# A change to a kernel

A Trainium2 kernel in raw Bass. Each change is traced through the code before it is run; then its result is given, and at the end why.

## The inputs

The reference program's inputs, by name, type and shape:

~~~text
x: float32 [32, 128, 2048]
itok_B_1_7: int32 [32]
itok_B_1_14: int32 [32]
L0_cond_weight: float32 [2048, 2048]
L0_cond_bias: float32 [2048]
L0_cond_lora_a_weights: float32 [8, 16, 2048]
L0_cond_lora_b_weights: float32 [8, 2048, 16]
L0_cond_scaling_factors: float32 [8]
L1_cond_weight: float32 [16, 2048, 2048]
~~~

## The kernel

This version passes the check below.

~~~python
from contextlib import ExitStack
import concourse.bass as bass
from concourse import mybir
F32 = mybir.dt.float32
F32R = mybir.dt.float32r
I32 = mybir.dt.int32
ALU = mybir.AluOpType
P = 128
NB = 32
T = 16
HT = 8
G = 4
NG = 4
NQ = 8
NA = 8
RANK = 16
NW = 16
C1 = 4
NU = 8
K = 7
LORA_K = (2, 3, 5, 6)
NRAW = 8
NWS = 4
NOST = 4
LB0 = 3
MM = 0.2267
LEAD = 8.0
SAVE_AFTER = 5
def plan_blocks():
    blocks = []
    held = []
    for g in range(NG):
        for k in range(K):
            if k in (2, 5):
                blocks.append(("LA", g, 1 if k == 2 else 3))
            late = []
            for o in range(HT):
                blocks.append(("W", g, k, o))
                if held:
                    blocks += held
                    held = []
                if k == 6:
                    late.append(("LB", g, k, o))
                    if o:
                        blocks.append(late.pop(0))
            if k in (0, 4):
                blocks.append(("LA", g, 0 if k == 0 else 2))
            held += late
        for h in range(2):
            for kc in range(C1):
                for u in range(NU):
                    for j in range(3):
                        blocks.append(("S", g, h, kc, u, j))
                        if held:
                            blocks += held
                            held = []
    return blocks
COST = {"W": 24 * MM, "LA": 16 * MM, "LB": 0.24}
LORA_COST = 0.24
def raws_of(kind, index):
    if kind == "W":
        g, k, o = index
        if g and k in (1, 4, 5, 6):
            return [("scratch", k, o)]
        return [[("w0", o, 0)],
                [("w0", o, 0), ("w0", o + HT, 0), ("w0", o + HT, 1)],
                [("w0", o, 1)],
                [("w0", o + HT, 1)],
                [("w0", o + HT, 0), ("w0", o, 0)],
                [("scratch", 1, o), ("w0", o, 1)],
                [("w0", o + HT, 0), ("w0", o + HT, 1)]][k]
    if kind == "X":
        g, k, b = index
        b11, b21, b12, b22 = (("x", g, h, b, i) for h in range(2) for i in range(2))
        return [[b11],
                [b12, b22, b11],
                [b21],
                [("t2", g, b), b21],
                [b12, b22],
                [b22],
                [b11, b12]][k]
    if kind == "LA":
        g, i = index
        if i == 3:
            return [("a0", g, 1, 0), ("a0", g, 1, 1)]
        return [("a0", g, i // 2, i % 2)]
    if kind == "BS":
        return [("bt",) + index]
    if kind == "S":
        return [("w1",) + index]
    return []
def saved(kind, index):
    return (kind == "W" and index[0] == 0 and index[1] in (1, 4, 5, 6)) or (kind == "X" and index[1] == 1)
def pool_steps(kind, index):
    if kind == "W":
        g, k, o = index
        steps = []
        if g == 0:
            steps = {1: ["sub"], 4: ["sub"], 5: ["sub"], 6: ["add"]}.get(k, [])
        if k in (0, 3) or (g == 0 and k in (4, 6)):
            steps = steps + ["eye"]
        return steps
    if kind == "X":
        return {1: ["sub", "add"], 3: ["sub"], 4: ["sub"], 6: ["sub"]}.get(index[1], [])
    if kind == "LA":
        return {2: ["neg"], 3: ["add"]}.get(index[1], [])
    if kind == "S":
        g, h, kc, u, j = index
        return ["eye2"] if u // 2 == kc else []
    return []
def program(nc, xt, a0, w0, w1, bt, bias, row, col, seq, half, scal, eye, out):
    blocks = plan_blocks()
    at = {b: n for n, b in enumerate(blocks)}
    ts, te, now = [], [], 0.0
    for b in blocks:
        ts.append(now)
        now += COST[b[0]] if b[0] != "S" else (12 if b[5] == 0 else 6) * MM
        now += LORA_COST if b[0] == "W" and b[2] in (2, 3, 5) else 0.0
        te.append(now)
    slots = [b for b in blocks if b[0] in ("W", "LA", "S")]
    slot_of = {b: n for n, b in enumerate(slots)}
    def slot_done(n):
        b = slots[n]
        return at[b[:5] + (2,)] if b[0] == "S" and b[5] == 1 else at[b]
    def half_of(g, k):
        return (g + k) % 2
    def unit_of(g, s):
        return (HT * ((g + 1) % 2) if s < HT else HT * (g % 2)) + s % HT
    def half_done(g, k):
        if k >= 2:
            return at["LA", g, (k - 2) // 2] if k in (2, 6) else at["W", g, k - 2, HT - 1]
        if g == 0:
            return None
        return at["S", g - 1, 1, C1 - 1, 3 if k == 0 else NU - 1, 2]
    def y_done(g, h, u):
        if h == 1:
            return at["S", g, 0, C1 - 1, u, 2]
        return at["W", g, 6 if u >= 4 else 5, HT - 1]
    splits = []
    for n, b in enumerate(slots):
        free = te[slot_done(n - NWS)] if n >= NWS else -100.0 + n
        splits.append((max(free + 0.2, ts[at[b]] - LEAD if n > 1 else -100), ts[at[b]], b[0], b[1:]))
    for g in range(NG):
        for k in range(K):
            n = half_done(g, k)
            need = ts[at["LA", g, 1 if k == 2 else 3] if k in (2, 5) else at["W", g, k, 0]]
            free = te[n] if n is not None else -42.0 + 42.0 * k
            for b in range(G):
                key = free + 0.3 + (need - free) * (b + 0.2) / 4.6
                splits.append((key, need, "X", (g, k, b)))
        for h in range(2):
            for u in range(NU):
                free, need = te[y_done(g, h, u)], ts[at["S", g, h, 0, u, 0]]
                if h == 1:
                    key = free + 3.0
                elif u < 4:
                    key = free + 4.0 + 9.0 * u
                else:
                    key = free + 1.5 + 3.0 * (u - 4)
                splits.append((key, need, "Y", (g, h, u)))
        for i, k in enumerate(LORA_K):
            for q in range(2):
                need = ts[at["W", g, k, 0]]
                splits.append((need - 16.0 + q, need, "BS", (g, i, q)))
    splits.sort()
    number = {(kind, *index): n for n, (_, _, kind, index) in enumerate(splits)}
    place, prior, landed, raws = [], [], [], {}
    owner = [None] * NRAW
    fills = [0] * NRAW
    saves, save_count = {}, [0] * NRAW
    pool_no, pool_total = {}, 0
    for n, (_, _, kind, index) in enumerate(splits):
        raws[n] = []
        for what in raws_of(kind, index):
            r = len(place)
            k = r % NRAW
            place.append(k)
            prior.append(owner[k])
            fills[k] += 16 * {"a0": G, "bt": 2}.get(what[0], 1)
            landed.append(fills[k])
            raws[n].append((r, what))
            owner[k] = r
        if saved(kind, index):
            save_count[raws[n][-1][0] % NRAW] += 16
            saves[n] = (raws[n][-1][0], save_count[raws[n][-1][0] % NRAW])
        for step, what in enumerate(pool_steps(kind, index)):
            pool_total += 1
            pool_no[n, step] = pool_total
    split_of = {}
    for n in raws:
        for i, (r, what) in enumerate(raws[n]):
            split_of[r] = (n, i, what)
    dadd_no = {number["W", 0, 1, o]: o + 1 for o in range(HT)}
    ev_no, count = {}, 0
    for g in range(NG):
        for k in range(1, K):
            for o in range(HT):
                for part in range(2 if k in (4, 6) else 1):
                    count += 1
                    ev_no[g, k, o, part] = count
    def out_no(g, h, kc, b):
        return ((g * 2 + h) * C1 + kc) * G + b
    with ExitStack() as ctx:
        def sb(name, shape, dt=F32):
            return ctx.enter_context(nc.sbuf_tensor(name, shape, dt))
        def sem(name):
            return ctx.enter_context(nc.semaphore(name))
        ops = sb("ops", [P, 2 * HT, 2, 512], F32R)
        cb = sb("cb", [P, 4, HT, 512])
        ws = sb("ws", [P, NWS, 2, 1024], F32R)
        raw = sb("raw", [P, NRAW, 1024])
        bs = sb("bs", [P, 2, 2, 1024], F32R)
        lows = sb("lows", [P, G * P], F32R)
        ost = sb("ost", [P, NOST, 512])
        eye_s = sb("eye_s", [P, P])
        bias_s = sb("bias_s", [P, T])
        sorted_f = sb("sorted_f", [P, 3, NB])
        order_i = sb("order_i", [1, 5, NB], I32)
        mask = sb("mask", [P, NB])
        part_s = sb("part_s", [P, NB])
        half_s = sb("half_s", [P, NB])
        scal_s = sb("scal_s", [P, NA])
        first = cb[:, 3].rearrange("p o n -> p (o n)")
        wide = first[0:NB, 0:3 * P].rearrange("p (k n) -> p k n", k=3)
        table = first[0:NB, 384:387]
        row_f, same = first[0:NB, 400:432], first[0:NB, 432:464]
        earlier, key = first[0:NB, 464:496], first[0:NB, 496:528]
        odd, base = first[0:NB, 528:560], first[0:NB, 560:592]
        put, ones = first[0:NB, 592:624], first[0:NB, 624:656]
        key_col, rank = first[0:NB, 656:657], first[0:NB, 658:659]
        odd_i = first[0:NB, 660:692].bitcast(I32)
        row_i, col_i = first[0:NB, 704:736].bitcast(I32), first[0:NB, 736:738].bitcast(I32)
        seq_s = first[0:NB, 768:768 + 4 * NB]
        places, index_row, below, diag = (seq_s[:, NB * i:NB * i + NB] for i in range(4))
        index_col = first[0:NB, 900:901]
        bank = [ctx.enter_context(nc.psum_tensor(f"acc{i}", [P, 512], F32)) for i in range(8)]
        acca = bank[7]
        s_const = sem("s_const")
        s_eye = sem("s_eye")
        s_ids = sem("s_ids")
        s_ones = sem("s_ones")
        s_key = sem("s_key")
        s_count = sem("s_count")
        s_put = sem("s_put")
        s_order = sem("s_order")
        s_mask = sem("s_mask")
        s_raw = [sem(f"s_raw{i}") for i in range(NRAW)]
        s_save = [sem(f"s_save{i}") for i in range(NRAW)]
        s_pool = sem("s_pool")
        s_dadd = sem("s_dadd")
        s_hi = sem("s_hi")
        s_lo = sem("s_lo")
        s_mm = sem("s_mm")
        s_ev0 = sem("s_ev0")
        s_v = sem("s_v")
        s_low = sem("s_low")
        s_ev1 = sem("s_ev1")
        s_out = [sem(f"s_out{i}") for i in range(NOST)]
        w0_sums = nc.dram_tensor("w0_sums", (4, HT, P, 1024), F32).ap()
        x_sums = nc.dram_tensor("x_sums", (NG, G, P, 1024), F32).ap()
        sum_of = {1: 0, 4: 1, 5: 2, 6: 3}
        def raw_tile(n, i):
            kind, index = splits[n][2:4]
            t = raw[:, place[raws[n][i][0]], :]
            if kind == "BS":
                return t[0:2 * RANK]
            return t[:, 0:512] if kind == "LA" else t
        def cube(g, h, u):
            return cb[:, 2 * h + u // 4, 2 * u % HT:2 * u % HT + 2, :]
        def bank_of(b):
            if b[0] in ("W", "LB"):
                _, g, k, o = b
                return bank[o % 4] if k == 6 else bank[4 + (HT * k + o) % 3]
            return None
        def l1_bank(h, kc, b):
            return bank[(0 if (h * C1 + kc) % 2 else 4) + b]
        scalar_tasks, vector_tasks, stores = [], [], []
        for n, (key_, _, kind, index) in enumerate(splits):
            scalar_tasks.append((key_, n, "hi", index))
            vector_tasks.append((key_ + 1.2, n, "lo", index))
            if n in dadd_no:
                vector_tasks.append((key_ - 0.5, n, "dadd", index))
        vector_tasks.append((10.0, 0, "mask", None))
        for g in range(NG):
            for i in range(2):
                vector_tasks.append((te[at["LA", g, 2 * i + 1]] + 0.2, 2 * g + i, "low", None))
            for o in range(HT):
                scalar_tasks.append((te[at["W", g, 0, o]] + 0.5, g * HT + o, "ev0", (g, 0, o, 0)))
                for k in range(1, K):
                    vector_tasks.append((te[at["W", g, k, o]] + 0.5, 0, "ev0", (g, k, o, 0)))
                    if k in (4, 6):
                        b = ("LB" if k == 6 else "W", g, k, o)
                        vector_tasks.append((te[at[b]] + 0.5, 1, "ev0", (g, k, o, 1)))
            for h in range(2):
                for kc in range(C1):
                    for b in range(G):
                        end = te[at["S", g, h, kc, NU - 1, max(0, b - 1)]]
                        i = out_no(g, h, kc, b)
                        scalar_tasks.append((end + 0.6, i, "ev1", (g, h, kc, b)))
                        stores.append((end + 3.0, i, (g, h, kc, b)))
        scalar_tasks.sort(key=lambda t: t[:2])
        vector_tasks.sort(key=lambda t: t[:2])
        stores.sort()
        def load_order(eng, what, q):
            top = (NB, NW, NA, 2)[what]
            lo, hi = (G * q, G * q + G) if what < 3 else (2 * q + 1, 2 * q + 2)
            _, values = nc.values_load_multi_w_load_instructions(
                order_i[0:1, what, lo:hi], engines=[eng.engine], min_val=0, max_val=top - 1)
            return values
        def load_flags(eng, what, top):
            _, values = nc.values_load_multi_w_load_instructions(
                order_i[0:1, what, 0:T], engines=[eng.engine], min_val=0, max_val=top)
            return values
        block = ctx.enter_context(nc.Block())
        @block.sync
        def _(eng):
            registers = {}
            def order(q, what):
                if (what, q) not in registers:
                    registers.pop((what, q - 4 if what == 0 else q - 2), None)
                    registers[what, q] = load_order(eng, what, q)
                return registers[what, q]
            eng.dma_start(row_i, row).then_inc(s_ids, 16)
            eng.dma_start(col_i, col).then_inc(s_ids, 16)
            eng.dma_start(first[0:NB, 768:768 + 4 * NB + 5], seq).then_inc(s_ids, 16)
            eng.dma_start(eye_s[:], eye).then_inc(s_eye, 16)
            def store(i, where):
                g, h, kc, b = where
                batch = order(2 * g + h, 0)[b]
                eng.wait_ge(s_ev1, i + 1)
                eng.dma_start(out[bass.ds(batch, 1), :, kc * 512:(kc + 1) * 512].rearrange("a p n -> (a p) n"),
                              ost[:, i % NOST, :]).then_inc(s_out[i % NOST], 16)
            def save(n):
                kind, index = splits[n][2:4]
                r, _ = saves[n]
                if n in dadd_no:
                    eng.wait_ge(s_dadd, dadd_no[n])
                else:
                    eng.wait_ge(s_pool, pool_no[n, len(pool_steps(kind, index)) - 1])
                dst = w0_sums[sum_of[index[1]], index[2]] if kind == "W" else x_sums[index[0], index[2]]
                eng.dma_start(dst, raw[:, place[r], :]).then_inc(s_save[place[r]], 16)
            stored, waiting, ordered = 0, [], False
            for r in range(len(place)):
                n, i, what = split_of[r]
                while waiting and raws[waiting[0]][-1][0] + SAVE_AFTER <= r:
                    save(waiting.pop(0))
                if prior[r] is not None:
                    m, j, _ = split_of[prior[r]]
                    while stored < len(stores) and stores[stored][0] <= splits[m][0]:
                        store(*stores[stored][1:])
                        stored += 1
                    kind, index = splits[m][2:4]
                    if j + 1 < len(raws[m]):
                        if m in dadd_no and j == 1:
                            eng.wait_ge(s_dadd, dadd_no[m])
                        else:
                            eng.wait_ge(s_pool, pool_no[m, j])
                    else:
                        eng.wait_ge(s_lo, m + 1)
                        if m in saves:
                            eng.wait_ge(s_save[place[r]], saves[m][1])
                if what[0] not in ("w0", "scratch", "t2") and not ordered:
                    ordered = True
                    eng.wait_ge(s_order, 4)
                dst, done = raw[:, place[r], :], s_raw[place[r]]
                if what[0] == "w0":
                    eng.dma_start(dst, w0[what[1], what[2]]).then_inc(done, 16)
                elif what[0] == "scratch":
                    eng.dma_start(dst, w0_sums[sum_of[what[1]], what[2]]).then_inc(done, 16)
                elif what[0] == "t2":
                    eng.dma_start(dst, x_sums[what[1], what[2]]).then_inc(done, 16)
                elif what[0] == "x":
                    _, g, h, b, ih = what
                    src = xt[bass.ds(order(2 * g + h, 0)[b], 1), ih].rearrange("a p n -> (a p) n")
                    eng.dma_start(dst, src).then_inc(done, 16)
                elif what[0] == "a0":
                    _, g, h, ih = what
                    for b in range(G):
                        src = a0[bass.ds(order(2 * g + h, 2)[b], 1), ih].rearrange("a p n -> (a p) n")
                        eng.dma_start(dst[:, P * b:P * b + P], src).then_inc(done, 16)
                elif what[0] == "bt":
                    _, g, k, q = what
                    h, oh = k // 2, k % 2
                    for b in range(2):
                        src = bt[bass.ds(order(2 * g + h, 2)[2 * q + b], 1), :, oh * 1024:(oh + 1) * 1024]
                        eng.dma_start(dst[RANK * b:RANK * (b + 1)], src.rearrange("a r n -> (a r) n"))\
                            .then_inc(done, 16)
                else:
                    _, g, h, kc, u, j = what
                    q = 2 * g + h
                    src = w1[bass.ds(order(q, 1)[j + (j > 0)], 1), kc, u].rearrange("a p n -> (a p) n")
                    cond = {"cond": order(q, 3)[0], "cond_hint": False} if j == 2 else {}
                    eng.dma_start(dst, src, **cond).then_inc(done, 16)
                if r == 3:
                    eng.dma_start(half_s[:], half).then_inc(s_const, 16)
                    eng.dma_start(scal_s[:], scal).then_inc(s_const, 16)
                    eng.dma_start(bias_s[:], bias).then_inc(s_const, 16)
                if n in saves and i + 1 == len(raws[n]):
                    waiting.append(n)
            for i in range(stored, len(stores)):
                store(*stores[i][1:])
            for k in range(NOST):
                eng.wait_ge(s_out[k], 16 * (NB * C1 // NOST))
        @block.gpsimd
        def _(eng):
            eng.memset(ones, 1.0).then_inc(s_ones, 1)
            eng.wait_ge(s_eye, 16)
            for n, (_, _, kind, index) in enumerate(splits):
                steps = pool_steps(kind, index)
                for i, step in enumerate(steps):
                    if step in ("sub", "add"):
                        for j in range(2):
                            if not (i and j == 0):
                                r = raws[n][i + j][0]
                                eng.wait_ge(s_raw[place[r]], landed[r])
                        if i:
                            eng.wait_ge(s_pool, pool_no[n, i - 1])
                        a, b = raw_tile(n, i), raw_tile(n, i + 1)
                        eng.tensor_tensor(b, b, a, ALU.subtract if step == "sub" else ALU.add).then_inc(s_pool, 1)
                        continue
                    r = raws[n][-1][0]
                    t = raw_tile(n, len(raws[n]) - 1)
                    if i:
                        eng.wait_ge(s_pool, pool_no[n, i - 1])
                    else:
                        eng.wait_ge(s_raw[place[r]], landed[r])
                    if step == "eye":
                        v = t[:, P * index[2]:P * index[2] + P]
                        eng.tensor_tensor(v, v, eye_s[:], ALU.add).then_inc(s_pool, 1)
                    elif step == "neg":
                        eng.tensor_scalar(t, t, -1.0, None, ALU.mult).then_inc(s_pool, 1)
                    else:
                        c = 2 * index[3] % 4
                        for s2 in range(2):
                            v = t[:, 512 * s2 + P * (c + s2):512 * s2 + P * (c + s2) + P]
                            ins = eng.tensor_tensor(v, v, eye_s[:], ALU.add)
                        ins.then_inc(s_pool, 1)
        def a_view(n):
            return ws[:, n % NWS, 0, :].rearrange("p (t n) -> p t n", t=HT)
        def split_views(n):
            kind, index = splits[n][2:4]
            if kind == "BS":
                g, i, q = index
                src, dst = raw_tile(n, 0), bs[:, i % 2, q, :]
                return [(src, dst[0:32]), (src, dst[32:64])], [(src, None, dst[96:128]), (src, dst[0:32], dst[64:96])]
            if kind == "Y":
                g, h, u = index
                k = unit_of(g, 2 * u)
                v, hi, lo = cube(g, h, u), ops[:, k:k + 2, 0, :], ops[:, k:k + 2, 1, :]
                return [(v, hi)], [(v, hi, lo)]
            t = raw_tile(n, len(raws[n]) - 1)
            if kind == "X":
                g, k, b = index
                i = HT * half_of(g, k)
                v = t.rearrange("p (t n) -> p t n", t=HT)
                hi, lo = (ops[:, i:i + HT, w, P * b:P * b + P] for w in range(2))
            elif kind == "LA":
                v = t.rearrange("p (b t r) -> p t b r", t=HT, r=RANK)
                dst = a_view(slot_of[(kind,) + index]).rearrange("p t (b r) -> p t b r", r=RANK)
                hi, lo = dst[:, :, 0:G], dst[:, :, G:2 * G]
            else:
                k = slot_of[(kind,) + index] % NWS
                v, hi, lo = t, ws[:, k, 0, :], ws[:, k, 1, :]
            return [(v, hi)], [(v, hi, lo)]
        @block.scalar
        def _(eng):
            for _, n, what, index in scalar_tasks:
                if what == "ev1":
                    g, h, kc, b = index
                    if n >= NOST:
                        eng.wait_ge(s_out[n % NOST], 16 * (n // NOST))
                    eng.wait_ge(s_mm, at["S", g, h, kc, NU - 1, max(0, b - 1)] + 1)
                    eng.copy(ost[:, n % NOST, :], l1_bank(h, kc, b)[:]).then_inc(s_ev1, 1)
                    continue
                if what == "ev0":
                    g, k, o, _ = index
                    if g:
                        eng.wait_ge(s_lo, number["Y", g - 1, 0, o // 2] + 1)
                    else:
                        eng.wait_ge(s_order, 4)
                    eng.wait_ge(s_mm, at["W", g, k, o] + 1)
                    eng.copy(cb[:, 0, o, :], bank_of(("W", g, k, o))[:]).then_inc(s_v, 1)
                    continue
                kind = splits[n][2]
                if n in dadd_no:
                    eng.wait_ge(s_dadd, dadd_no[n])
                elif pool_steps(kind, index):
                    eng.wait_ge(s_pool, pool_no[n, len(pool_steps(kind, index)) - 1])
                elif raws[n]:
                    r = raws[n][-1][0]
                    eng.wait_ge(s_raw[place[r]], landed[r])
                if kind in ("W", "LA", "S"):
                    m = slot_of[(kind,) + index]
                    if m >= NWS:
                        eng.wait_ge(s_mm, slot_done(m - NWS) + 1)
                elif kind == "X":
                    m = half_done(*index[:2])
                    if m is not None:
                        eng.wait_ge(s_mm, m + 1)
                elif kind == "Y":
                    g, h, u = index
                    eng.wait_ge(s_mm, y_done(g, h, u) + 1)
                    final = ((g, 2, 2 * u + 1, 0), (g, 4, 2 * u - HT + 1, 1),
                             (g, 6, 2 * u + 1, 0), (g, 6, 2 * u - HT + 1, 1))[2 * h + u // 4]
                    eng.wait_ge(s_ev0, ev_no[final])
                elif kind == "BS":
                    g, i, q = index
                    if i >= 2:
                        eng.wait_ge(s_mm, at["W", g, LORA_K[i - 2], HT - 1] + 1)
                    elif g:
                        eng.wait_ge(s_mm, at["LB" if i else "W", g - 1, LORA_K[i + 2], HT - 1] + 1)
                for src, hi in split_views(n)[0]:
                    ins = eng.copy(hi, src)
                ins.then_inc(s_hi, 1)
        @block.vector
        def _(eng):
            eng.wait_ge(s_ids, 48)
            eng.tensor_copy(row_f, row_i).then_inc(s_key, 1)
            eng.tensor_copy(table[:, 1:3], col_i).then_inc(s_key, 1)
            eng.tensor_copy(table[:, 0:1], index_col).then_inc(s_key, 1)
            eng.wait_ge(s_key, 3)
            eng.tensor_scalar(same, row_f, table[:, 1:2], None, ALU.is_equal).then_inc(s_key, 1)
            eng.scalar_tensor_tensor(out=base, in0=row_f, scalar=float(NB), in1=index_row,
                                     op0=ALU.mult, op1=ALU.add).then_inc(s_key, 1)
            eng.tensor_copy(wide, table.unsqueeze(2).to_broadcast([NB, 3, P])).then_inc(s_key, 1)
            eng.wait_ge(s_key, 4)
            eng.tensor_tensor(earlier, same, below, ALU.mult).then_inc(s_key, 1)
            eng.wait_ge(s_count, 1)
            counted = acca[0:NB, 0:2 * NB]
            eng.tensor_copy(odd_i, counted[:, NB:2 * NB]).then_inc(s_key, 1)
            eng.wait_ge(s_key, 8)
            eng.tensor_scalar(odd_i, odd_i, 1, None, ALU.bitwise_and).then_inc(s_key, 1)
            eng.tensor_copy(key, counted[:, NB:2 * NB]).then_inc(s_key, 1)
            eng.wait_ge(s_key, 10)
            eng.tensor_tensor(key, key, odd_i, ALU.subtract).then_inc(s_key, 1)
            eng.wait_ge(s_key, 11)
            eng.tensor_tensor(key, counted[:, 0:NB], key, ALU.subtract).then_inc(s_key, 1)
            eng.wait_ge(s_key, 12)
            eng.tensor_scalar(key, key, 1.5, -2048.0, ALU.is_gt, ALU.mult).then_inc(s_key, 1)
            eng.wait_ge(s_key, 13)
            eng.tensor_tensor(key, key, base, ALU.add).then_inc(s_key, 1)
            eng.wait_ge(s_key, 14)
            eng.tensor_tensor(odd, key, diag, ALU.mult).then_inc(s_key, 1)
            eng.wait_ge(s_key, 15)
            eng.tensor_reduce(key_col, odd, mybir.AxisListType.X, ALU.add).then_inc(s_key, 1)
            eng.wait_ge(s_key, 16)
            eng.tensor_scalar(same, key, key_col[:, 0:1], None, ALU.is_lt).then_inc(s_key, 1)
            eng.wait_ge(s_key, 17)
            eng.tensor_reduce(rank, same, mybir.AxisListType.X, ALU.add).then_inc(s_key, 1)
            eng.wait_ge(s_key, 18)
            eng.tensor_scalar(put, places, rank[:, 0:1], None, ALU.is_equal).then_inc(s_key, 1)
            eng.wait_ge(s_put, 1)
            eng.tensor_copy(sorted_f[:].rearrange("p k b -> p (k b)"), acca[:, 0:3 * NB]).then_inc(s_order, 1)
            eng.wait_ge(s_order, 1)
            eng.tensor_copy(order_i[:, 0:3, :], sorted_f[0:1]).then_inc(s_order, 1)
            pairs = sorted_f[0:1, 1, :].rearrange("p (q two) -> p q two", two=2)
            eng.tensor_tensor(order_i[:, 3, 0:T], pairs[:, :, 0], pairs[:, :, 1], ALU.not_equal)\
                .then_inc(s_order, 1)
            eng.wait_ge(s_order, 3)
            eng.tensor_scalar(order_i[:, 4, 0:T], order_i[:, 3, 0:T], -3.0, 3.0, ALU.mult, ALU.add)\
                .then_inc(s_order, 1)
            idsb_f = sorted_f[:, 2, :]
            for _, n, what, index in vector_tasks:
                if what == "mask":
                    eng.wait_ge(s_const, 48)
                    eng.tensor_scalar(mask[:], idsb_f, 0.0, scal_s[:, 0:1], ALU.is_equal, ALU.mult)\
                        .then_inc(s_mask, 1)
                    for a in range(1, NA):
                        eng.tensor_scalar(part_s[:], idsb_f, float(a), scal_s[:, a:a + 1], ALU.is_equal,
                                          ALU.mult).then_inc(s_mask, 1)
                        eng.wait_ge(s_mask, 2 * a)
                        eng.tensor_tensor(mask[:], mask[:], part_s[:], ALU.add).then_inc(s_mask, 1)
                        eng.wait_ge(s_mask, 2 * a + 1)
                    eng.tensor_tensor(mask[:], mask[:], half_s[:], ALU.mult).then_inc(s_mask, 1)
                    eng.wait_ge(s_mask, 2 * NA)
                    continue
                if what == "dadd":
                    eng.wait_ge(s_pool, pool_no[n, 0])
                    r = raws[n][2][0]
                    eng.wait_ge(s_raw[place[r]], landed[r])
                    a, b = raw_tile(n, 1), raw_tile(n, 2)
                    eng.tensor_tensor(b, b, a, ALU.add).then_inc(s_dadd, 1)
                    continue
                if what == "low":
                    g, i = n // 2, n % 2
                    eng.wait_ge(s_mm, at["LA", g, 2 * i + 1] + 1)
                    if n:
                        eng.wait_ge(s_mm, at["W", g, 3, HT - 1] + 1 if i else at["LB", g - 1, 6, HT - 1] + 1)
                    for q in range(2):
                        b, to_ = G * n + 2 * q, 2 * P * q
                        for src_row, to in ((32 * q, 0), (32 * q, 64), (64 + 32 * q, 96)):
                            m = mask[src_row:src_row + 32, b:b + 2].unsqueeze(2).to_broadcast([32, 2, P])
                            acc = acca[src_row:src_row + 32, to_:to_ + 2 * P].rearrange("p (b t) -> p b t", b=2)
                            dst = lows[to:to + 32, to_:to_ + 2 * P].rearrange("p (b t) -> p b t", b=2)
                            ins = eng.tensor_tensor(dst, acc, m, ALU.mult)
                    ins.then_inc(s_low, 1)
                    eng.wait_ge(s_low, 2 * n + 1)
                    for b in range(G):
                        src_row, cols = 32 * (b // 2), slice(P * b, P * b + P)
                        ins = eng.scalar_tensor_tensor(
                            out=lows[32:64, cols], in0=acca[src_row:src_row + 32, cols],
                            scalar=mask[src_row:src_row + 32, G * n + b:G * n + b + 1], in1=lows[0:32, cols],
                            op0=ALU.mult, op1=ALU.subtract)
                    ins.then_inc(s_low, 1)
                    continue
                if what == "ev0":
                    g, k, o, part = index
                    acc = bank_of(("W", g, k, o))[:]
                    b = ("LB" if k == 6 and part else "W", g, k, o)
                    c11, c21, c12, c22 = (cb[:, i, o, :] for i in range(4))
                    lo_bias, hi_bias = bias_s[:, o:o + 1], bias_s[:, HT + o:HT + o + 1]
                    if k in (1, 2):
                        eng.wait_ge(s_v, g * HT + o + 1)
                    if g and (k, part) in ((1, 0), (3, 0), (4, 0)):
                        h, u = {1: (1, 0), 3: (0, 4), 4: (1, 4)}[k]
                        eng.wait_ge(s_lo, number["Y", g - 1, h, u + o // 2] + 1)
                    if k in (3, 4, 5):
                        eng.wait_ge(s_ev0, ev_no[g, 1, o, 0] if k == 3 else ev_no[g, k - 1, o, 0])
                    if k == 2:
                        eng.wait_ge(s_ev0, ev_no[g, 1, o, 0])
                    if k == 6:
                        eng.wait_ge(s_ev0, ev_no[g, 4, o, 0] if part else ev_no[g, 5, o, 0])
                    eng.wait_ge(s_mm, at[b] + 1)
                    if k == 1:
                        ins = eng.tensor_tensor(c12, acc, c11, ALU.add)
                    elif k == 2:
                        ins = eng.scalar_tensor_tensor(out=c11, in0=acc, scalar=lo_bias, in1=c11,
                                                       op0=ALU.add, op1=ALU.add)
                    elif k == 3:
                        ins = eng.scalar_tensor_tensor(out=c21, in0=acc, scalar=hi_bias, in1=c12,
                                                       op0=ALU.add, op1=ALU.add)
                    elif k == 4 and part == 0:
                        ins = eng.tensor_tensor(c22, acc, c12, ALU.add)
                    elif k == 4:
                        ins = eng.tensor_tensor(c21, acc, c21, ALU.add)
                    elif k == 5:
                        ins = eng.scalar_tensor_tensor(out=c12, in0=acc, scalar=lo_bias, in1=c12,
                                                       op0=ALU.add, op1=ALU.add)
                    elif part == 0:
                        ins = eng.tensor_tensor(c12, acc, c12, ALU.add)
                    else:
                        ins = eng.scalar_tensor_tensor(out=c22, in0=acc, scalar=hi_bias, in1=c22,
                                                       op0=ALU.add, op1=ALU.add)
                    ins.then_inc(s_ev0, 1)
                    continue
                eng.wait_ge(s_hi, n + 1)
                for src, hi, lo in split_views(n)[1]:
                    ins = eng.tensor_tensor(lo, src, hi, ALU.subtract) if hi is not None else eng.tensor_copy(lo, src)
                ins.then_inc(s_lo, 1)
        @block.tensor
        def _(eng):
            eng.wait_ge(s_ones, 1)
            eng.wait_ge(s_key, 7)
            eng.matmul(acca[0:NB, 0:NB], ones, same, start=True, stop=True)
            eng.matmul(acca[0:NB, NB:2 * NB], ones, earlier, start=True, stop=True).then_inc(s_count, 1)
            eng.wait_ge(s_key, 19)
            for k in range(3):
                ins = eng.matmul(acca[:, NB * k:NB * (k + 1)], wide[:, k, :], put, start=True, stop=True)
            ins.then_inc(s_put, 1)
            eng.wait_ge(s_order, 4)
            differ, turned = load_flags(eng, 3, 1), load_flags(eng, 4, 3)
            for blk in blocks:
                if blk[0] == "LA":
                    _, g, i = blk
                    k = (0, 2, 4, 5)[i]
                    n, h = slot_of[blk], HT * half_of(g, k)
                    eng.wait_ge(s_lo, number[blk] + 1)
                    if i % 2:
                        eng.wait_ge(s_lo, max(number["X", g, k, b] for b in range(G)) + 1)
                    elif i == 0 and g:
                        eng.wait_ge(s_ev1, out_no(g - 1, 1, 2, 3) + 1)
                    elif i == 2:
                        eng.wait_ge(s_low, 4 * g + 2)
                    for t in range(HT):
                        for w in range(2):
                            ins = eng.matmul(acca[:], a_view(n)[:, t, :], ops[:, h + t, w, :],
                                             start=(i % 2 == 0 and t == 0 and w == 0),
                                             stop=(i % 2 == 1 and t == HT - 1 and w == 1))
                    ins.then_inc(s_mm, 1)
                elif blk[0] == "W":
                    _, g, k, o = blk
                    n, h, acc = slot_of[blk] % NWS, HT * half_of(g, k), bank_of(blk)[:]
                    if o == 0 and k not in (2, 5):
                        eng.wait_ge(s_lo, max(number["X", g, k, b] for b in range(G)) + 1)
                    eng.wait_ge(s_lo, number[blk] + 1)
                    if k == 6:
                        if o >= 4:
                            eng.wait_ge(s_ev0, ev_no[g, 6, o - 4, 1])
                        elif g:
                            eng.wait_ge(s_ev1, out_no(g - 1, 1, 3, o) + 1)
                    elif k == 0 and o < 3:
                        if g:
                            eng.wait_ge(s_ev1, out_no(g - 1, 1, 2, o) + 1)
                    else:
                        k2, o2 = (HT * k + o - 3) // HT, (HT * k + o - 3) % HT
                        if k2 == 0:
                            eng.wait_ge(s_v, g * HT + o2 + 1)
                        else:
                            eng.wait_ge(s_ev0, ev_no[g, k2, o2, 1 if k2 == 4 else 0])
                    for t in range(HT):
                        wh, wl = ws[:, n, 0, P * t:P * t + P], ws[:, n, 1, P * t:P * t + P]
                        xh, xl = ops[:, h + t, 0, :], ops[:, h + t, 1, :]
                        eng.matmul(acc, wh, xh, start=(t == 0), stop=False)
                        eng.matmul(acc, wh, xl, start=False, stop=False)
                        if t == HT - 1 and k in (2, 3, 5):
                            i = LORA_K.index(k)
                            if o == 0:
                                eng.wait_ge(s_lo, max(number["BS", g, i, q] for q in range(2)) + 1)
                                eng.wait_ge(s_low, 4 * g + 2 * (i // 2) + 2)
                            for q in range(2):
                                cols = slice(2 * P * q, 2 * P * q + 2 * P)
                                eng.matmul(acc[:, cols], bs[:, i % 2, q, P * o:P * o + P], lows[:, cols],
                                           start=False, stop=False)
                        ins = eng.matmul(acc, wl, xh, start=False, stop=(t == HT - 1))
                    ins.then_inc(s_mm, 1)
                elif blk[0] == "LB":
                    _, g, k, o = blk
                    acc = bank_of(blk)[:]
                    if o == 0:
                        eng.wait_ge(s_lo, max(number["BS", g, 3, q] for q in range(2)) + 1)
                    eng.wait_ge(s_ev0, ev_no[g, 6, o, 0])
                    for q in range(2):
                        cols = slice(2 * P * q, 2 * P * q + 2 * P)
                        ins = eng.matmul(acc[:, cols], bs[:, 1, q, P * o:P * o + P], lows[:, cols],
                                         start=False, stop=True, skip_group_check=True)
                    ins.then_inc(s_mm, 1)
                else:
                    _, g, h, kc, u, j = blk
                    c = h * C1 + kc
                    if u == 0:
                        for b in ((0, 1), (2,), (3,))[j]:
                            if c >= 2:
                                eng.wait_ge(s_ev1, out_no(g, (c - 2) // C1, (c - 2) % C1, b) + 1)
                            elif c == 1:
                                eng.wait_ge(s_ev0, ev_no[g, 6, 4 + b, 1])
                            elif b < 3:
                                eng.wait_ge(s_ev0, ev_no[g, 5, 5 + b, 0])
                            else:
                                eng.wait_ge(s_low, 4 * g + 4)
                    if kc == 0 and j == 0:
                        eng.wait_ge(s_lo, number["Y", g, h, u] + 1)
                    eng.wait_ge(s_lo, number[blk] + 1)
                    n = slot_of[blk] % NWS
                    for s2 in range(2):
                        unit = unit_of(g, 2 * u) + s2
                        wh, wl = (ws[:, n, w, 512 * s2:512 * s2 + 512] for w in range(2))
                        if j == 2:
                            m = (n - 1) % NWS
                            q = 2 * (2 * g + h) + 1
                            slot = differ[q] + m if m < n else turned[q]
                            wh, wl = (ws[:, bass.ds(slot, 1), w, 512 * s2:512 * s2 + 512]
                                      .rearrange("p a n -> p (a n)") for w in range(2))
                        for b in ((0, 1), (2,), (3,))[j]:
                            acc = l1_bank(h, kc, b)[:]
                            yh, yl = (ops[:, unit, w, P * b:P * b + P] for w in range(2))
                            begin, end = u == 0 and s2 == 0, u == NU - 1 and s2 == 1
                            eng.matmul(acc, yh, wh, start=begin, stop=False)
                            eng.matmul(acc, yh, wl, start=False, stop=False)
                            ins = eng.matmul(acc, yl, wh, start=False, stop=end)
                    ins.then_inc(s_mm, 1)
def kernel(x, itok_B_1_7, itok_B_1_14, L0_cond_weight, L0_cond_bias, L0_cond_lora_a_weights,
           L0_cond_lora_b_weights, L0_cond_scaling_factors, L1_cond_weight):
    import numpy as np
    import concourse.bacc as bacc
    from concourse.bass_utils import run_bass_kernel_spmd as run
    c = np.ascontiguousarray
    x = np.asarray(x)
    at = np.arange(NB)
    quad, lane = at // G, at % G
    places = np.where(lane < 2, 2 * quad + lane, NB // 2 + 2 * quad + lane - 2)
    arrays = {
        "xt": c(x.reshape(NB, P, 2, HT, P).transpose(0, 2, 4, 3, 1)).reshape(NB, 2, P, HT * P),
        "a0": c(np.asarray(L0_cond_lora_a_weights).reshape(NA, RANK, 2, HT, P).transpose(0, 2, 4, 3, 1))
        .reshape(NA, 2, P, HT * RANK),
        "w0": c(np.asarray(L0_cond_weight).reshape(T, P, 2, HT, P).transpose(0, 2, 4, 3, 1)).reshape(T, 2, P, HT * P),
        "w1": c(np.asarray(L1_cond_weight).reshape(NW, C1, 512, NU, 2, P).transpose(0, 1, 3, 5, 4, 2))
        .reshape(NW, C1, NU, P, 1024),
        "bt": c(np.asarray(L0_cond_lora_b_weights).transpose(0, 2, 1)),
        "bias": c(np.asarray(L0_cond_bias).reshape(T, P).T),
        "row": c(np.broadcast_to(np.asarray(itok_B_1_14).reshape(1, NB), (NB, NB))),
        "col": c(np.stack([np.asarray(itok_B_1_14), np.asarray(itok_B_1_7)], axis=1)),
        "seq": c(np.hstack([np.tile(places, (NB, 1)), np.tile(at, (NB, 1)), at[:, None] < at[None, :],
                            np.eye(NB), np.tile(at[:, None], (1, 5))]).astype(np.float32)),
        "half": c((np.arange(P)[:, None] % 32 // RANK == np.arange(NB)[None, :] % 2).astype(np.float32)),
        "scal": c(np.broadcast_to(np.asarray(L0_cond_scaling_factors).reshape(1, NA), (P, NA))),
        "eye": np.eye(P, dtype=np.float32),
    }
    nc = bacc.Bacc("TRN2", target_bir_lowering=False, num_devices=1, dynamic_dma_scratch_size=1024)
    aps = {name: nc.dram_tensor(name, a.shape, mybir.dt.from_np(a.dtype), kind="ExternalInput").ap()
           for name, a in arrays.items()}
    o = nc.dram_tensor("out", (NB, P, T * P), F32, kind="ExternalOutput").ap()
    program(nc, **aps, out=o)
    r = run(nc, [arrays], core_ids=[0])
    return r.results[0]["out"]
~~~

## The check

Each version is built for the chip and then run in the instruction-level simulator with its race detector on. The run must end, and the outputs must be finite and agree with the reference within bounds. A version can fail by a data race, a semaphore race, a deadlock, NaN or inf, wrong values, a read of memory that it has not written, or a refusal by the build. The simulator fills memory that was never written with NaN and refuses most reads of bytes that still belong to an earlier tile.

## Change 1, to the kernel above

~~~diff
--- before.py
+++ after.py
@@ -19,6 +19,7 @@
 NU = 8
 K = 7
 LORA_K = (2, 3, 5, 6)
+LATE_K = (2, 5, 6)
 NRAW = 8
 NWS = 4
 NOST = 4
@@ -39,7 +40,7 @@
                 if held:
                     blocks += held
                     held = []
-                if k == 6:
+                if k in LATE_K:
                     late.append(("LB", g, k, o))
                     if o:
                         blocks.append(late.pop(0))
@@ -115,7 +116,7 @@
     for b in blocks:
         ts.append(now)
         now += COST[b[0]] if b[0] != "S" else (12 if b[5] == 0 else 6) * MM
-        now += LORA_COST if b[0] == "W" and b[2] in (2, 3, 5) else 0.0
+        now += LORA_COST if b[0] == "W" and b[2] == 3 else 0.0
         te.append(now)
     slots = [b for b in blocks if b[0] in ("W", "LA", "S")]
     slot_of = {b: n for n, b in enumerate(slots)}
@@ -191,13 +192,11 @@
         for i, (r, what) in enumerate(raws[n]):
             split_of[r] = (n, i, what)
     dadd_no = {number["W", 0, 1, o]: o + 1 for o in range(HT)}
-    ev_no, count = {}, 0
-    for g in range(NG):
-        for k in range(1, K):
-            for o in range(HT):
-                for part in range(2 if k in (4, 6) else 1):
-                    count += 1
-                    ev_no[g, k, o, part] = count
+    def tile_done(g, k, o, part=0):
+        return at["LB" if k in (2, 5) or (k == 6 and part) else "W", g, k, o]
+    evictions = sorted((te[tile_done(g, k, o, part)], part, (g, k, o, part)) for g in range(NG) for k in range(1, K)
+                       for o in range(HT) for part in range(2 if k in (4, 6) else 1))
+    ev_no = {what: i + 1 for i, (_, _, what) in enumerate(evictions)}
     def out_no(g, h, kc, b):
         return ((g * 2 + h) * C1 + kc) * G + b
     with ExitStack() as ctx:
@@ -287,10 +286,8 @@
             for o in range(HT):
                 scalar_tasks.append((te[at["W", g, 0, o]] + 0.5, g * HT + o, "ev0", (g, 0, o, 0)))
                 for k in range(1, K):
-                    vector_tasks.append((te[at["W", g, k, o]] + 0.5, 0, "ev0", (g, k, o, 0)))
-                    if k in (4, 6):
-                        b = ("LB" if k == 6 else "W", g, k, o)
-                        vector_tasks.append((te[at[b]] + 0.5, 1, "ev0", (g, k, o, 1)))
+                    for part in range(2 if k in (4, 6) else 1):
+                        vector_tasks.append((te[tile_done(g, k, o, part)] + 0.5, part, "ev0", (g, k, o, part)))
             for h in range(2):
                 for kc in range(C1):
                     for b in range(G):
@@ -506,9 +503,9 @@
                 elif kind == "BS":
                     g, i, q = index
                     if i >= 2:
-                        eng.wait_ge(s_mm, at["W", g, LORA_K[i - 2], HT - 1] + 1)
+                        eng.wait_ge(s_mm, at["W" if i == 3 else "LB", g, LORA_K[i - 2], HT - 1] + 1)
                     elif g:
-                        eng.wait_ge(s_mm, at["LB" if i else "W", g - 1, LORA_K[i + 2], HT - 1] + 1)
+                        eng.wait_ge(s_mm, at["LB", g - 1, LORA_K[i + 2], HT - 1] + 1)
                 for src, hi in split_views(n)[0]:
                     ins = eng.copy(hi, src)
                 ins.then_inc(s_hi, 1)
@@ -606,7 +603,6 @@
                 if what == "ev0":
                     g, k, o, part = index
                     acc = bank_of(("W", g, k, o))[:]
-                    b = ("LB" if k == 6 and part else "W", g, k, o)
                     c11, c21, c12, c22 = (cb[:, i, o, :] for i in range(4))
                     lo_bias, hi_bias = bias_s[:, o:o + 1], bias_s[:, HT + o:HT + o + 1]
                     if k in (1, 2):
@@ -620,7 +616,7 @@
                         eng.wait_ge(s_ev0, ev_no[g, 1, o, 0])
                     if k == 6:
                         eng.wait_ge(s_ev0, ev_no[g, 4, o, 0] if part else ev_no[g, 5, o, 0])
-                    eng.wait_ge(s_mm, at[b] + 1)
+                    eng.wait_ge(s_mm, tile_done(g, k, o, part) + 1)
                     if k == 1:
                         ins = eng.tensor_tensor(c12, acc, c11, ALU.add)
                     elif k == 2:
@@ -702,11 +698,10 @@
                         xh, xl = ops[:, h + t, 0, :], ops[:, h + t, 1, :]
                         eng.matmul(acc, wh, xh, start=(t == 0), stop=False)
                         eng.matmul(acc, wh, xl, start=False, stop=False)
-                        if t == HT - 1 and k in (2, 3, 5):
+                        if t == HT - 1 and k == 3:
                             i = LORA_K.index(k)
                             if o == 0:
                                 eng.wait_ge(s_lo, max(number["BS", g, i, q] for q in range(2)) + 1)
-                                eng.wait_ge(s_low, 4 * g + 2 * (i // 2) + 2)
                             for q in range(2):
                                 cols = slice(2 * P * q, 2 * P * q + 2 * P)
                                 eng.matmul(acc[:, cols], bs[:, i % 2, q, P * o:P * o + P], lows[:, cols],
@@ -715,13 +710,15 @@
                     ins.then_inc(s_mm, 1)
                 elif blk[0] == "LB":
                     _, g, k, o = blk
-                    acc = bank_of(blk)[:]
+                    acc, i = bank_of(blk)[:], LORA_K.index(k)
                     if o == 0:
-                        eng.wait_ge(s_lo, max(number["BS", g, 3, q] for q in range(2)) + 1)
-                    eng.wait_ge(s_ev0, ev_no[g, 6, o, 0])
+                        eng.wait_ge(s_lo, max(number["BS", g, i, q] for q in range(2)) + 1)
+                        eng.wait_ge(s_low, 4 * g + 2 * (i // 2) + 2)
+                    if k == 6:
+                        eng.wait_ge(s_ev0, ev_no[g, 6, o, 0])
                     for q in range(2):
                         cols = slice(2 * P * q, 2 * P * q + 2 * P)
-                        ins = eng.matmul(acc[:, cols], bs[:, 1, q, P * o:P * o + P], lows[:, cols],
+                        ins = eng.matmul(acc[:, cols], bs[:, i % 2, q, P * o:P * o + P], lows[:, cols],
                                          start=False, stop=True, skip_group_check=True)
                     ins.then_inc(s_mm, 1)
                 else:
~~~

### Trace

1. Hunks in order.
 - `LATE_K = (2, 5, 6)` is added.
 - `plan_blocks` emits `LB` blocks for k = 2 and 5 as well as 6.
 - The time model charges the extra LoRA cost inside `W` only for k = 3.
 - `ev_no` is now numbered from sorted `te[tile_done(...)]`. This affects the meaning of every `s_ev0` wait.
 - Vector `ev0` tasks are keyed by `tile_done`.
 - The `BS` reuse waits on `s_mm` point at `LB` for k = 2, 5 and 6 (buffer `bs`, slot i % 2).
 - The vector eviction waits for `tile_done`.
 - The PE `W` block runs LoRA matmuls only for k = 3 and loses its `s_low` wait.
 - The PE `LB` block serves k = 2, 5, 6 with slot i % 2. It gains an `s_low` wait, and its `s_ev0` wait is limited to k = 6.

2. Block order for k = 2. LA(1) comes first, then W0, W1, LB0, W2, LB1, ..., W7, LB6. `late` still holds LB7, and `held += late` carries it over. At k = 3 the order is W(3,0), then `blocks += held` gives LB(2,7), then W(3,1). For k = 5: LA(3), W0, W1, LB0, ..., W7, LB6, then W(6,0), LB(5,7), W(6,1), LB(6,0). LB(6,7) follows the first S block, as before. Each LB is emitted once, and each block increments `s_mm` once, so `at[b] + 1` remains the right value.

3. Can another tile take the bank between W and its LB? k = 2 uses `bank[4 + (16 + o) % 3]`: o = 0 bank 5, o = 1 bank 6, o = 2 bank 4, o = 7 bank 6 (23 % 3 = 2). LB(2,0) runs after W(2,1), so only bank 6 was touched between. W(3,0) is 24 % 3 = 0, bank 4, and LB(2,7) writes bank 6. The next user of bank 6 is W(3,2). For k = 5, o = 7: 47 % 3 = 2, bank 6; W(6,0) uses bank 0. No clash.

4. Does the LB add onto the sum? W starts its group with `start=(t == 0)` over all 512 columns and 128 partitions, which sets the bits. The Trainium skill's PSUM page says a matmul without the first flag adds where the bit is set, and that only TensorE instructions change the bits. No first-flag matmul hits that bank before LB (step 3). W closes with `stop=(t == HT - 1)`, and the LB matmuls carry `skip_group_check=True`. The last flag has no observable effect on the bits. The sum is correct.

5. New numbering: does the count match the order in which Vector executes evictions? `evictions` sorts on (te, part); `vector_tasks` sorts on (te + 0.5, part). Distinct tiles finish at least 0.24 apart. Only k = 4 parts 0 and 1 share a block, and part breaks that tie in both sorts. The new crossings are ev(3,0) before ev(2,7) and ev(6,0,0) before ev(5,7), and both lists agree. Vector is a strict FIFO, and each eviction increments once. The counts match.

6. Do waits that leaned on the old order still cover their data?
 - k = 3 reads c12 and waits for ev(1,o).
 - k = 4 waits for ev(3,o), covering c12 and c21.
 - k = 5 rewrites c12 after ev(4,o,0), which is after the last read of the old c12.
 - (6,o,0) waits ev(5,o); for o = 0 that was counted long before. For o = 7, ev(5,7) is ahead of (6,7,0) in the queue.
 - (6,o,1) waits ev(4,o,0), the writer of c22.
 - k = 2 touches only c11, after `s_v` and ev(1,o).
 - For Y, `final` for c11 is (g,2,2u+1,0). Evictions within one k keep o order, so tile 2u is counted too.
 All close.

7. Bank reuse on PE. W(2,3) waits ev(2,0), which needs LB(2,0), two blocks after W(2,0) and already issued. W(3,1) waits ev(2,6); LB(2,6) is before W(3,0). W(3,2) waits for (24 + 2 - 3) = 23, thus ev(2,7); LB(2,7) lies before W(3,1). W(3,3) waits ev(3,0), which has a smaller number. S at c = 0 waits ev(5,5+b) for b < 3: o = 5, 6, 7 give banks 4, 5, 6, the ones it takes for these b. ev(5,7) now waits for LB(5,7), so the LB write is covered. Vector reads each bank only after `tile_done(...) + 1`, and nothing writes it until that eviction, so the skill's bank-collision rule is met.

8. `lows`: was the removed `s_low` wait needed? W(3,0) uses `lows`, and its old value was 4g + 2*(1//2) + 2 = 4g + 2. LB(2,0) waits i = 0: 4g + 2, earlier on the same PE queue. LB(5,0) waits i = 2: 4g + 4; LB(6,*) follows. Overwrites: low i = 1 waits `at["W", g, 3, HT - 1]`, behind LB(2,7) on PE. The next group's low waits LB(g-1,6,7), behind LB(5,7). PE matmuls complete in program order per the skill's TensorE page, so reads are finished before either overwrite.

9. `bs` slots. k = 2 and 5 use slot 0, k = 3 and 6 slot 1. BS i = 2 waits LB(g,2,7); i = 3 waits W(g,3,7). In the next group i = 0 waits LB(g-1,5,7) and i = 1 waits LB(g-1,6,7). Each is the last reader. LB(2,7), after W(3,0), reads slot 0 while W(3,0) used slot 1. The fill is awaited: LB at o == 0 waits `number["BS", g, i, q]` for i of its own k, and W(3,0) waits for i = 1. Is `i` now bound in the LB branch? Yes, on the `acc, i =` line; k is 2, 5 or 6, all in `LORA_K`.

10. Deadlock by queue order. Vector stops at ev(2,7) until LB(2,7), which needs W(3,0), which needs the low halves of its weights and of X k = 3. The weight split frees after W(2,4): its lo key is at most about te(W(2,4)) + 1.4 or ts(W(3,0)) - 6.8, both earlier than te(LB(2,7)) + 0.5. X b = 3 falls at about 0.70 of the gap plus 1.5, also before. ev(5,7) needs W(6,0) likewise, and X k = 6 is keyed the same way. The low task, at te(LA1) + 0.2, precedes ev(2,0). BS keys are 16 before their W(k,0); for k = 5 the awaited LB(2,7) is more than 40 earlier. LB(6,0) waits ev(6,0,0), queued after ev(5,6) and before ev(5,7), neither of which depends on LB(6,0). No cycle.

11. Does the shifted schedule disturb the loads? Before, k = 2 cost 8 × 0.24 inside W; now seven LBs come before W(3,0), so the start moves 0.24 earlier. k = 0 and 1 of group 0, where `dadd` runs, come before that and keep their times. Raw ring waits derive from the same sorted list, and slot reuse still waits `s_save`, eight raws on. The scratch reads come far later. Closed.

12. Half and Y reuse. `half_done` and `y_done` name W(k,7), not LB. LB reads only `bs` and `lows`, never `ops`, so that is sufficient. Weight slots likewise are read only by W.

13. Weighing. No fault was found. The riskiest new access is LB(2,7) adding into bank 6 after W(3,0), with its eviction out of k order. It is closed by `eng.wait_ge(s_mm, tile_done(g, k, o, part) + 1)` and by W(3,2) waiting on the renumbered `ev_no`. The removed `s_low` wait is closed by the one in LB(2,0). Remaining doubt is a queue-order cycle in an unworked spot. The forecast is a pass.

Verdict before the run: it passes the check (chance of passing: 90 in 100).

### Result

The version passed the check. It also gave the right result on a Trainium2 chip.

## Why change 1 passed

A near version failed with a data race:

~~~text
PsumBankConflict: PSUM bank conflict (core 0): PE WRITE(acc6) and the earlier DVE READ(acc6) both use PSUM bank 6, partitions 0-31, and nothing orders them: the earlier instruction is DVE instruction #128 and engine PE is only synchronized with DVE instructions through #127.
[cut]
~~~

From that version to this one:

~~~diff
--- before.py
+++ after.py
@@ -193,13 +193,9 @@
             split_of[r] = (n, i, what)
     dadd_no = {number["W", 0, 1, o]: o + 1 for o in range(HT)}
-    ev_no, count = {}, 0
-    for g in range(NG):
-        for k in range(1, K):
-            for o in range(HT):
-                for part in range(2 if k in (4, 6) else 1):
-                    count += 1
-                    ev_no[g, k, o, part] = count
     def tile_done(g, k, o, part=0):
         return at["LB" if k in (2, 5) or (k == 6 and part) else "W", g, k, o]
+    evictions = sorted((te[tile_done(g, k, o, part)], part, (g, k, o, part)) for g in range(NG) for k in range(1, K)
+                       for o in range(HT) for part in range(2 if k in (4, 6) else 1))
+    ev_no = {what: i + 1 for i, (_, _, what) in enumerate(evictions)}
     def out_no(g, h, kc, b):
         return ((g * 2 + h) * C1 + kc) * G + b
~~~

The riskiest point is the eviction count. The change runs `LB(g,2,7)` after `W(g,3,0)`, so Vector, whose tasks are sorted by finish time, evicts (3,0) before (2,7). PE waits for these two evictions by the value of `s_ev0`.

The near version kept the nested-loop numbering. In group 0, (2,7) had number 16, but the 16th eviction performed was (3,0) and (2,7) was the 17th. `W(0,3,2)` waits for tile 3·8+2−3 = 23, that is (2,7), and writes bank 4+26%3 = 6. Its wait for 16 could pass while Vector still read bank 6. The message fits: a PE write on `acc6`, one DVE instruction short (#127 against #128). It does not name the blocks, so this pair is likely.

The passing version builds `ev_no` from `evictions = sorted((te[tile_done(g, k, o, part)], part, ...))`, the same order as the Vector tasks, so (2,7) gets 17.

The kernel before the change was safe for k = 2 because its LoRA term sat inside `W`. Its k = 6 numbers were already out of order, but the larger `s_ev0` waits of earlier `LB` blocks on PE covered them.

The rule that a count names an event only if numbers follow execution order comes from the code. The bank rule comes from the Trainium skill's PSUM page and the message.

The trace in hindsight. Step 5, which compares both sort orders and names the (3,0)/(2,7) crossing, decides it; step 7 ties it to `W(3,2)`, which step 3 names as the next user of bank 6.

Step 10, "BS keys are 16 before their W(k,0)": the key is `need - 16.0 + q`, so 16 or 15.

Step 12, "`half_done` and `y_done` name W(k,7)": they name `LA` for k = 2 and 6, `S` for k = 0 and 1 after group 0, and `S` for `y_done` with h = 1. None is an `LB`, so the conclusion stands.

Step 12, "Weight slots likewise are read only by W": `LA` and `S` blocks read `ws` too; `LB` does not.

The pass settles step 13's doubt about a queue-order cycle.

To carry over. When a change delays some completions past later tiles on an engine whose tasks are sorted by time, check that the semaphore number of each event is taken from that same order. Check in particular the tile where two phases cross and the next user of its PSUM bank.
